# A change to a kernel

A Trainium2 kernel in raw Bass for eight cores. Each change is traced through the code before it is run; then its result is given, and at the end why.

## The inputs

From the reference program:

~~~python
kernel_name = 'mk_dlrm_tower_d1_rec_r8_030a97'
~~~

The reference program's inputs, by name, type and shape, before any split over the cores:

~~~text
dense_ctx: float32 [2048, 16]
ids: int32 [2048, 40]
tbl_0: float32 [12500, 32]
tbl_1: float32 [1250, 32]
tbl_2: float32 [12500, 32]
tbl_3: float32 [125000, 32]
tbl_4: float32 [1000, 32]
tbl_5: float32 [1250, 32]
tbl_6: float32 [12500, 32]
tbl_7: float32 [1250, 32]
tbl_8: float32 [125000, 32]
tbl_9: float32 [1000, 32]
tbl_10: float32 [1000, 32]
tbl_11: float32 [12500, 32]
tbl_12: float32 [1250, 32]
tbl_13: float32 [12500, 32]
tbl_14: float32 [1000, 32]
tbl_15: float32 [1250, 32]
tbl_16: float32 [1000, 32]
tbl_17: float32 [125000, 32]
tbl_18: float32 [12500, 32]
tbl_19: float32 [12500, 32]
tbl_20: float32 [12500, 32]
tbl_21: float32 [1250, 32]
tbl_22: float32 [12500, 32]
tbl_23: float32 [1000, 32]
tbl_24: float32 [1250, 32]
tbl_25: float32 [1250, 32]
tbl_26: float32 [1250, 32]
tbl_27: float32 [1000, 32]
tbl_28: float32 [12500, 32]
tbl_29: float32 [12500, 32]
tbl_30: float32 [12500, 32]
tbl_31: float32 [12500, 32]
tbl_32: float32 [1000, 32]
tbl_33: float32 [1000, 32]
tbl_34: float32 [12500, 32]
tbl_35: float32 [1000, 32]
tbl_36: float32 [12500, 32]
tbl_37: float32 [1250, 32]
tbl_38: float32 [1000, 32]
tbl_39: float32 [1000, 32]
W_top1: float32 [796, 512]
b_top1: float32 [512]
W_top2: float32 [512, 256]
b_top2: float32 [256]
W_top3: float32 [256, 1]
L0_rec_bilinear_matrices: float32 [780, 32, 32]
~~~

## The kernel

This version passes the check below. Parts that the changes do not touch are left out, as marked.

~~~python
from contextlib import ExitStack
import numpy as np
import concourse.bass as bass
from concourse import mybir
F32 = mybir.dt.float32
F32R = mybir.dt.float32r
I32 = mybir.dt.int32
ALU = mybir.AluOpType
ACT = mybir.ActivationFunctionType
AX = mybir.AxisListType
CORES = 8
NF = 40
E = 32
BATCH = 2048
B = BATCH // CORES
P = 128
TILES = B // P
NPAIR = NF * (NF - 1) // 2
DENSE = 16
H1, H2 = 512, 256
DIN = NPAIR + DENSE
BANK = 512
RUN = BANK // E
FAST = 256
M1, M2 = H1 // P, H2 // P
QUADS = P // E
DRING = 3
SRING = 3
TRING = 3
GMAX = 4
STACKS = 4
GROUPS = [(f, 4) for f in range(NF - 4, 0, -4)] + [(2, 2), (0, 2)]
NG = len(GROUPS)
CHUNKS = (16 * E,) * 5 + (64 * E, 51 * E)
NSEL = 5
UNIT = 2 * CHUNKS[0]
UNITS = NSEL * QUADS * CHUNKS[0] // UNIT
CUTS = 4
PIECES = [(c, n * x // cuts, n * (x + 1) // cuts)
          for c, n in enumerate(CHUNKS) for cuts in [1 if c < NSEL else CUTS] for x in range(cuts)]
NP = len(PIECES)
MLP = [("zt", 0)] + [("h1", m) for m in range(M1)] + [("h2", 0), ("y", 0)]
NMLP = len(MLP)
class Region:
    def __init__(self, b, j0=0, nj=0):
        self.b, self.j0, self.nj = b, j0, nj
        self.tail = b is None
        self.ii = [NF - 1] if self.tail else [2 * b, 2 * b + 1]
        self.n = NF // 2 if self.tail else 2 * nj
        self.kind = None
        self.z = self.w = None
        self.block = None
        self.off = None
    def runs(self):
        if self.tail:
            runs = [(NF - 1, a, min(RUN, self.n - a)) for a in range(0, self.n, RUN)]
        else:
            runs = [(i, x * self.nj, self.nj) for x, i in enumerate(self.ii)]
        return [(i, a * E, max(nj * E, FAST)) for i, a, nj in runs]
    def pairs(self):
        if self.tail:
            return [(NF - 1, j) for j in range(0, NF, 2)]
        return [(i, self.j0 + x + k) for x, i in enumerate(self.ii) for k in range(self.nj)]
class Plan:
    D_RUNS = (12, 15, 29, 31, 32)
    TAIL_AT = -11
    LATE_D = 2
    LOAD_AFTER = (-1, 0, -1, -1, 0, 1, -1, 0)
    TWO_SLOTS = 7
    POOL_BLK = (2, 3, 4)
    POOL_LEFT = (16, 16, 16)
    DVE_BLK = (0,)
    ACT_D = ((2,), (1, 2))
    ACT_PAIRS = 3
    URGENT = {"hi_w": -27.5, "lo_w": -11, "unit": 15, "save": 18, "hi": -7, "lo": 0, "tr": -34.5, "stack": -24,
              "mult": 28, "reduce": -36.5, "step": 0.5, "sum": 2, "bsum": -21, "mlp": 18.5, "mlp_save": -1,
              "pre": 13.5, "asum": -2}
    URGENT_LAST = {"hi_w": 32.5, "lo_w": -1, "unit": -5.5, "save": -22, "hi": -23.5, "lo": 2, "tr": -15,
                   "stack": -27.5, "mult": 8.5, "reduce": -4, "step": 2, "sum": 1, "bsum": -21, "mlp": 1,
                   "mlp_save": 6.5, "pre": -11.5, "asum": 3}
    NUDGE = {"step 62": -18, "sum 8 3": 15, "mlp 5 0": 12, "reduce 38": 12, "stack 1 6": 6, "hi 1 9": -6,
             "step 65": 6, "step 59": -3, "sum 7 14": -12, "sum 1 15": 6, "mult 53": -12, "lo_w 7": 6, "sum 3 16": -3}
    LOOK = 220
    ACT_FIXED, DVE_FIXED, SIGNAL, PASS = 60, 69, 350, 100
    GATHER_AT, GATHER = 7250, 1040
    LOAD_AT, LOAD = 4700, 730
    COPY_AT, COPY, COPY_AHEAD = 4510, 740, -11
    ACT_SUM = 214
    WARM = 34000
    def __init__(self):
        steps, run = [], 0
        blk, room = 0, P
        self.blk_n = [0]
# ... lines 94 to 119 left out
        r.kind = "D"
        steps.insert(len(steps) + self.TAIL_AT, r)
        self.steps = steps
        self.ns = ns = len(steps)
        self.end = TILES * ns
        self.nblk = len(self.blk_n)
        self.blk_z = [sum(self.blk_n[:k]) for k in range(self.nblk)]
        self.blk_first = [min(s for s, r in enumerate(steps) if r.block == k) for k in range(self.nblk)]
        self.blk_last = [max(s for s, r in enumerate(steps) if r.block == k) for k in range(self.nblk)]
        self.blk_steps = [[s for s, r in enumerate(steps) if r.block == k] for k in range(self.nblk)]
# ... lines 130 to 133 left out
        self.act_no = {g: x + 1 for x, g in enumerate(
            t * ns + self.d_steps[d] for t in range(TILES) for d in sorted(self.ACT_D[t]))}
        self.red_no = {g: x + 1 for x, g in enumerate(
            g for g in range(self.end) if (steps[g % ns].kind == "D" and g not in self.act_no) or
            (g >= (TILES - 1) * ns and steps[g % ns].block in self.DVE_BLK))}
        z = self.zd = sum(self.blk_n)
        late = self.d_steps[self.nd - self.LATE_D:]
        for s in self.d_steps:
# ... lines 142 to 160 left out
        self.rows = [None] * DIN
# ... lines 162 to 180 left out
            self.w_need.append([what for _, _, what in self.pieces[seen:need]])
            seen = max(seen, need)
        assert seen == len(self.pieces)
        of = {i: q for q, (f, n) in enumerate(GROUPS) for i in range(f, f + n)}
        self.x_need = [max(of[i] for i in r.ii) for r in steps]
        self.x_first = [min(s for s, r in enumerate(steps) if not r.tail and any(of[i] == q for i in r.ii))
                        for q in range(NG)]
        self.x_last = [max(s for s, r in enumerate(steps) if any(of[i] == q for i in r.ii)) for q in range(NG)]
        self.load_first = {}
        for q in range(NG):
            uses = [s for s, r in enumerate(steps) if any(of[j] == q for _, j in r.pairs())]
            self.load_first.setdefault(min(uses), []).append(q)
        self.rows_left = [E] * (TILES * self.nblk)
        for b, left in zip(self.POOL_BLK, self.POOL_LEFT):
            self.rows_left[self.nblk + b] = left
        for b in self.DVE_BLK:
            self.rows_left[(TILES - 1) * self.nblk + b] = 1
        counts = {"zt": self.kz, "h1": self.kc, "h2": M1 * M2, "y": M2}
        self.mlp_count = [counts[what] for what, _ in MLP]
        self.plan_orders()
    def plan_orders(self):
        steps, ns, nblk, end = self.steps, self.ns, self.nblk, self.end
        U = self.URGENT
        def gathered(t, q):
            f, n = GROUPS[q]
            return self.GATHER_AT + self.GATHER * (t * NF + NF - f)
# ... lines 207 to 212 left out
        done = {}
        copied = {}
        def when(what):
            kind = what[0]
            if kind == "gathered":
                return gathered(*what[1:])
            if kind == "loaded":
                return loaded[what[1]]
            if kind == "copied":
                c, q = what[1:]
                if c not in copied:
                    x = [when(("lo_w", x)) for x in range(NP) if PIECES[x][0] == c]
                    if c > NSEL:
                        x += [when(("copied", c - 1, QUADS - 1)), when(("unit", UNITS - 1))]
                    if None in x:
                        return None
                    copied[c] = max(x) + self.COPY_AT
                return copied[c] + self.COPY * CHUNKS[c] / CHUNKS[NSEL] * QUADS * (q + 1)
            if kind == "added":
                if what not in done:
                    g = what[1]
                    x = [when(("mult", g))]
                    y = [z for z in self.pool_steps if z < g]
                    if y:
                        x.append(when(("added", y[-1])))
                    if None in x:
                        return None
                    done[what] = max(x + [gathered(TILES - 1, NG - 1) - 1500]) + 150 + 2.1 * E // 2 * steps[g % ns].n
                return done[what]
            return done.get(what)
        self.pool_steps = [(TILES - 1) * ns + s for b in self.POOL_BLK for s in self.blk_steps[b]]
        def act(n):
            return n / 1.2 + self.ACT_FIXED
        def dve(n):
            return n / 0.96 + self.DVE_FIXED
# ... lines 248 to 251 left out
        kinds = {}
        def add(kind, what, engines, waits, urgency, t=0):
            lead = (self.URGENT_LAST if t else U)[kind] + self.NUDGE.get(" ".join(map(str, what)), 0)
            kinds.setdefault(kind, []).append((what, engines, waits, urgency + lead))
        for x, (c, lo, hi) in enumerate(PIECES):
            add("hi_w", ("hi_w", x), {"act": act(hi - lo) + 40}, [("loaded", x)], need_w[x])
# ... lines 258 to 261 left out
        for t in range(TILES):
            for q, (f, n) in enumerate(GROUPS):
                g, k = t * ns + self.x_first[q], t * NG + q
                old = [("tr",) + divmod(k - SRING, NG)] if k >= SRING else []
                add("hi", ("hi", t, q), {"act": act(n * E) + 40}, [("gathered", t, q)] + old, g, t)
                add("lo", ("lo", t, q), {"dve": dve(n * E)}, [("hi", t, q)], g, t)
                free = [("unit", UNITS - 1)] if f < 2 * QUADS and not t else []
                if t and q:
                    free.append(("step", self.x_last[q]))
                add("tr", ("tr", t, q), {"pe": n // 2 * self.PASS}, [("lo", t, q)] + free, g, t)
                add("stack", ("stack", t, q), {"act": 4 * act(n // 2 * P)}, [("tr", t, q)], g, t)
        def summed(g):
            if g not in self.act_no:
                return ("reduce", g)
            n = steps[g % ns].n
            return ("asum", g, (n - 1) // self.ACT_PAIRS * self.ACT_PAIRS)
        for g in range(end):
            t, s = divmod(g, ns)
            r = steps[s]
            waits = [("stack", t, self.x_need[s])]
            if t == 0:
                waits += [("save",) + w[1:] if w[0] == "unit" else ("copied",) + w[1:] for w in self.w_need[s]]
            add("step", ("step", g), {"pe": sum(c for _, _, c in r.runs()) / 2.4}, waits, g, t)
            waits = [("step", g)]
            if r.kind == "D":
                d = t * self.nd + self.d_index[s] - DRING
                if d >= 0:
                    waits.append(summed(d // self.nd * ns + self.d_steps[d % self.nd]))
                else:
                    waits += [("lo_w", x) for x in range(NSEL)]
            elif s == self.blk_first[r.block]:
                k = t * nblk + r.block
                if k == 1:
                    waits.append(("copied", NSEL, QUADS - 1))
                elif k > 1:
                    waits.append(("sum", k - 2, self.rows_left[k - 2] - 1))
            add("mult", ("mult", g), {"dve": dve(r.n * E)}, waits, g, t)
            if g in self.act_no:
                for x in range(0, r.n, self.ACT_PAIRS):
                    add("asum", ("asum", g, x), {"act": self.ACT_SUM * min(self.ACT_PAIRS, r.n - x)}, [("mult", g)], g, t)
            if g in self.red_no:
                add("reduce", ("reduce", g), {"dve": dve(r.n * E)}, [("mult", g)], g, t)
        for k in range(TILES * nblk - 1):
            t, b = divmod(k, nblk)
            rows = self.rows_left[k]
            by = (k + 2) // nblk * ns + self.blk_first[(k + 2) % nblk] if k + 2 < TILES * nblk else end
            for e in range(rows):
                last = t * ns + self.blk_last[b]
                by_whom = "reduce" if last in self.red_no else "added" if rows < E else "mult"
                waits = [(by_whom, last), ("bsum", k - 1)][:1 + (k > 0)] if e == 0 else []
                add("sum", ("sum", k, e), {"pe": self.PASS}, waits,
                    last + 2 + (by - last - 2) * (e + 1) / rows, t)
            add("bsum", ("bsum", k), {"act": act(P)}, [("sum", k, rows - 1)], by, t)
        for x, (what, m) in enumerate(MLP):
            g = ns + U["mlp"] * (x + 1) / len(MLP)
            for c in range(self.mlp_count[x]):
                waits = []
                if c == 0:
                    waits = [("mlp_save", x - 1)] if x else []
                    if what == "zt":
                        waits += [summed(s) for s in self.d_steps]
                    if what == "h1":
                        waits += [("bsum", nblk - 1)]
                add("mlp", ("mlp", x, c), {"pe": self.PASS * (1 if what == "zt" else 2)}, waits, g - U["mlp"])
            add("mlp_save", ("mlp_save", x), {"act": act(P) * (M2 if what in ("zt", "h2") else 1)},
                [("mlp", x, self.mlp_count[x] - 1)], g)
        for c in range(nblk - 1):
            add("pre", ("pre", c), {"pe": 2 * M1 * self.PASS}, [("bsum", (TILES - 1) * nblk + c)], end + c)
        free = {"act": 4700, "dve": 1000, "pe": 5000}
        self.order = {e: [] for e in free}
        self.slot, self.before = {}, {}
# ... lines 333 to 337 left out
        def slot_of(what):
            best = None
            for x in slots:
                t = 0 if used[x] is None else when(("save" if used[x][0] == "unit" else "mult", used[x][1]))
                if t is not None and (best is None or t < best[0]):
                    best = (t, x)
            return best
# ... lines 345 to 403 left out
def build_tower(nc, args, out, plan):
    steps, ns, nd, nblk = plan.steps, plan.ns, plan.nd, plan.nblk
    kc, kz = plan.kc, plan.kz
    ndmax = max(r.n for r in steps if r.kind == "D")
    tables = [args[f"tbl_{f}"] for f in range(NF)]
    ids, dense = args["ids"], args["dense_ctx"]
    out_rows = out.rearrange("(t b) o -> t (o b)", b=P)
    last = TILES - 1
    with ExitStack() as ctx:
        def sb(name, shape, dt=F32):
            return ctx.enter_context(nc.sbuf_tensor(name, shape, dt))
        def psum(name, shape, dt=F32):
            return ctx.enter_context(nc.psum_tensor(name, shape, dt))
        def sem(name):
            return ctx.enter_context(nc.semaphore(name))
        w_stack = sb("w_stack", [P, NPAIR * E], F32R)
        x_stack = sb("x_stack", [P, (NF + GMAX) * P], F32R)
        prod_blk = [sb(f"prod_blk{k}", [P, E * P]) for k in range(2)]
        prod_d = sb("prod_d", [P, DRING, ndmax * E])
        emb = [sb(f"emb{t}", [P, NF * E]) for t in range(TILES)]
        split = sb("split", [P, SRING, GMAX, 2, E])
        idx = [sb(f"idx{t}", [P, NF], I32) for t in range(TILES)]
        z = [sb(f"z{t}", [P, plan.nz]) for t in range(TILES)]
        zt = [sb(f"zt{t}", [P, kc, P]) for t in range(TILES)]
# ... lines 428 to 435 left out
        ident = sb("ident", [P, P])
        t_ps = psum("t_ps", [P, TRING, 2 * BANK])
        side_ps = psum("side_ps", [P, BANK])
        sum_ps = psum("sum_ps", [P, BANK])[:, 0:P]
# ... lines 440 to 443 left out
        piece_split = [sem(f"piece_split{x}") for x in range(NP)]
# ... lines 445 to 450 left out
        idx_in = [sem(f"idx_in{t}") for t in range(TILES)]
        dense_in = sem("dense_in")
        gathered = [[[sem(f"gathered{t}_{q}_{h}") for h in range(2)] for q in range(NG)] for t in range(TILES)]
        hi_done = sem("hi_done")
        lo_done = sem("lo_done")
        stack_tr = sem("stack_tr")
        stack_ready = sem("stack_ready")
        t_ready = sem("t_ready")
        prod_done = sem("prod_done")
        dsum_done = sem("dsum_done")
# ... lines 461 to 470 left out
        h2_end_act = sem("h2_end_act")
        h2_end_dve = sem("h2_end_dve")
        act_summed = sem("act_summed")
        pool_added = sem("pool_added")
        pool_summed = sem("pool_summed")
        y_end_done = sem("y_end_done")
        y_end_saved = sem("y_end_saved")
        y_stored = sem("y_stored")
# ... lines 479 to 491 left out
            raw.append(a[:, 0:n])
            lo_part.append(a[:, 0:n].bitcast(F32R))
            hi_part.append(a[:, n:2 * n].bitcast(F32R))
        sel = x_stack[:, 0:2 * QUADS * P].rearrange("p (q h m) -> p q h m", h=2, m=P)
        def rows_of(t, q):
            f, n = GROUPS[q]
            return emb[t][:, f * E:(f + n) * E].rearrange("p (f e) -> p f e", e=E)
        def split_of(t, q):
            return split[:, (t * NG + q) % SRING, 0:GROUPS[q][1], :, :]
        def pairs_of(r, t, slot):
            if r.tail:
                xj = emb[t][:, :].rearrange("p (b two e) -> p b two e", two=2, e=E)[:, :, 0, :]
                return t_ps[:, slot, 0:r.n * E].rearrange("p (n e) -> p n e", e=E), xj
            w = emb[t][:, r.j0 * E:(r.j0 + r.nj) * E]
            xj = bass.AP(w.tensor, w.offset, [list(w.ap[0]), [E, 2], [E, r.nj], [1, E]])
            tv = t_ps[:, slot, :].rearrange("p (two n e) -> p two n e", two=2, e=E)
            return tv[:, :, 0:r.nj, :], xj
        def blk_view(k):
            return prod_blk[k % 2][:, :].rearrange("p (e n) -> p e n", n=P)
        def blk_z(k):
            b = k - last * nblk
            return emb[0][:, b * P:b * P + plan.blk_n[b]]
        def x_col(i, t):
            return (i + (GMAX if i >= NF - GMAX and t == 1 else 0)) * P
        h1_end = [t_ps[:, plan.free_slot, x * BANK:x * BANK + M1 // 2 * P] for x in range(2)]
        busy = [x for x in range(TRING) if x != plan.free_slot]
        h2_end = [t_ps[:, busy[0], x * BANK:x * BANK + P] for x in range(M2)]
        y_end = t_ps[0:1, busy[1], 0:P]
        block = ctx.enter_context(nc.Block())
        @block.sync
        def _(sp):
            def load_piece(x):
                c, a, b = PIECES[x]
                sp.dma_start(raw[c][:, a:b], args[f"w_chunk{c}"][:, a:b]).then_inc(piece_in[x], 16)
            def copy_chunk(c):
                for x, (of, _, _) in enumerate(PIECES):
                    if of == c:
                        sp.wait_ge(piece_split[x], 1)
                n = CHUNKS[c]
                for q in range(QUADS):
                    col = plan.chunk_at[c] + q * n
                    for quad in range(QUADS):
                        part = hi_part[c] if quad < QUADS // 2 else lo_part[c]
                        sp.dma_start(w_stack[quad * E:(quad + 1) * E, col:col + n].bitcast(F32),
                                     part[q * E:(q + 1) * E, :].bitcast(F32)).then_inc(copied[c][q], 16)
            sp.dma_start(idx[0][:, :], ids[0:P, :]).then_inc(idx_in[0], 16)
            for x in range(NSEL):
                load_piece(x)
            sp.dma_start(idx[1][:, :], ids[P:2 * P, :]).then_inc(idx_in[1], 16)
            for x in range(NSEL, NP):
                q = plan.LOAD_AFTER[x - NSEL]
                if q >= 0:
                    for h in range(2):
                        sp.wait_ge(gathered[0][q][h], 16 * GROUPS[q][1] // 2)
                load_piece(x)
            copy_chunk(NSEL)
            sp.wait_ge(unit_made, UNITS)
            copy_chunk(NSEL + 1)
            zc = plan.z_dense - plan.zd
            for t in range(TILES):
                sp.dma_start(z[t][:, zc:zc + DENSE], dense[t * P:(t + 1) * P, :]).then_inc(dense_in, 16)
            for q in range(QUADS):
                sp.wait_ge(copied[NSEL + 1][q], 16 * QUADS)
            for c, (a, m) in enumerate(plan.kchunks):
                sp.dma_start(w1[0:m, c, :], args["w1"][a:a + m, :]).then_inc(w1_in, 16)
            sp.dma_start(w2[:, :, :], args["W_top2"].rearrange("(k p) n -> p k n", p=P)).then_inc(consts_in, 16)
            sp.dma_start(w3[:, :], args["w3"]).then_inc(consts_in, 16)
            sp.dma_start(b1[:, :], args["b1"]).then_inc(consts_in, 16)
            sp.dma_start(b2[:, :], args["b2"]).then_inc(consts_in, 16)
        @block.gpsimd
        def _(pool):
            for t in range(TILES):
                pool.wait_ge(idx_in[t], 16)
                if t == last:
                    for c in range(NSEL):
                        pool.wait_ge(piece_split[c], 1)
                for q, (f0, n) in enumerate(GROUPS):
                    for x, f in enumerate(range(f0 + n - 1, f0 - 1, -1)):
                        if x >= 2:
                            pool.wait_ge(gathered[t][q][x % 2], 16 * (x // 2))
                        elif t or q:
                            before_t, before_q = (t, q - 1) if q else (t - 1, NG - 1)
                            pool.wait_ge(gathered[before_t][before_q][x], 16 * GROUPS[before_q][1] // 2)
                        pool.indirect_dma_start(
                            out=emb[t][:, f * E:(f + 1) * E], out_offset=None, in_=tables[f],
                            in_offset=bass.IndirectOffsetOnAxis(ap=idx[t][:, f:f + 1], axis=0),
                        ).then_inc(gathered[t][q][x % 2], 16)
            adds = 0
            for b, left in zip(plan.POOL_BLK, plan.POOL_LEFT):
                blk = blk_view(last * nblk + b)
                for x in range(0, len(plan.blk_steps[b]), 2):
                    some = plan.blk_steps[b][x:x + 2]
                    h, mine = E // 2, {}
                    while h >= left:
                        for s in some:
                            a, n = steps[s].off, steps[s].n
                            if h == E // 2:
                                pool.wait_ge(prod_done, last * ns + s + 1)
                            else:
                                pool.wait_ge(pool_added, mine[s])
                            m = pool.tensor_tensor(blk[:, 0:h, a:a + n], blk[:, 0:h, a:a + n],
                                                   blk[:, h:2 * h, a:a + n], ALU.add)
                            if h == left:
                                m.then_inc(pool_summed, 1)
                            else:
                                m.then_inc(pool_added, 1)
                                adds += 1
                                mine[s] = adds
                        h //= 2
        @block.scalar
        def _(act):
            act.dma_start(ident[:, :], args["ident"]).then_inc(ident_in, 16)
            act.wait_ge(ident_in, 16)
            act.wait_ge(sel_zero, 1)
# ... lines 606 to 675 left out
            def save_z(c):
                rows = plan.kchunks[c][1]
                act.wait_ge(z_end_tr, c - nblk + 1)
                act.copy(zt[last][0:rows, c, :],
                         side_ps[0:rows, (c - nblk) * P:(c - nblk + 1) * P]).then_inc(z_end_saved, 1)
# ... lines 681 to 691 left out
            act.wait_ge(y_end_done, 1)
            act.copy(y_row[last][:, :], y_end).then_inc(y_end_saved, 1)
            act.wait_ge(y_end_saved, 1)
            act.dma_start(out_rows[last:last + 1, :], y_row[last][:, :]).then_inc(y_stored, 16)
            act.wait_ge(y_stored, 16 * TILES)
        @block.vector
        def _(dve):
            dve.memset(sel.bitcast(F32), 0.0).then_inc(sel_zero, 1)
            def reduce(g):
                t, b = divmod(g, ns)
                r = steps[b]
                dve.wait_ge(prod_done, g + 1)
                if r.kind == "P":
                    k = t * nblk + r.block
                    part = prod_blk[k % 2][:, r.off * E:(r.off + r.n) * E].rearrange("p (n e) -> p n e", e=E)
                    dve.tensor_reduce(blk_z(k)[:, r.off:r.off + r.n], part, AX.X, ALU.add).then_inc(dsum_done, 1)
                    return
                k = plan.d_index[b]
                dve.tensor_reduce(z[t][:, r.z - plan.zd:r.z - plan.zd + r.n],
                                  prod_d[:, (t * nd + k) % DRING, 0:r.n * E].rearrange("p (n e) -> p n e", e=E),
                                  AX.X, ALU.add).then_inc(dsum_done, 1)
            for what, *n in plan.order["dve"]:
                if what == "lo_w":
# ... lines 715 to 717 left out
                    dve.tensor_tensor(lo_part[c][:, a:b], raw[c][:, a:b], hi_part[c][:, a:b].bitcast(F32),
                                      ALU.subtract).then_inc(piece_split[x], 1)
                elif what == "save":
                    u, = n
                    dve.wait_ge(unit_made, u + 1)
                    dve.tensor_copy(w_stack[:, u * UNIT:(u + 1) * UNIT],
                                    t_ps[:, plan.slot["unit", u], 0:UNIT]).then_inc(unit_saved[u], 1)
                elif what == "lo":
                    t, q = n
                    for h in range(2):
                        dve.wait_ge(gathered[t][q][h], 16 * GROUPS[q][1] // 2)
                    dve.wait_ge(hi_done, t * NG + q + 1)
                    part = split_of(t, q)
                    dve.tensor_tensor(part[:, :, 1, :], rows_of(t, q), part[:, :, 0, :],
# ... lines 732 to 734 left out
                else:
                    g, = n
                    t, s = divmod(g, ns)
                    r = steps[s]
                    for q in plan.load_first.get(s, []):
                        for h in range(2):
                            dve.wait_ge(gathered[t][q][h], 16 * GROUPS[q][1] // 2)
                    dve.wait_ge(t_ready, g + 1)
                    tv, xj = pairs_of(r, t, plan.slot["step", g])
                    if r.kind == "P":
                        k = t * nblk + r.block
                        if s == plan.blk_first[r.block]:
                            if k == 1:
                                for q in range(QUADS):
                                    dve.wait_ge(copied[NSEL][q], 16 * QUADS)
                            elif k > 1:
                                dve.wait_ge(bsum_done, k - 1)
                        if g in plan.red_no:
                            dst = prod_blk[k % 2][:, r.off * E:(r.off + r.n) * E].rearrange(
                                "p (two n e) -> p two n e", two=2, e=E)
                        else:
                            dst = blk_view(k)[:, :, r.off:r.off + r.n].rearrange("p e (two n) -> p two n e", two=2)
                    else:
                        k = t * nd + plan.d_index[s]
                        if k == 0:
                            for c in range(NSEL):
                                dve.wait_ge(piece_split[c], 1)
                        if k >= DRING:
                            before, d = divmod(k - DRING, nd)
                            before = before * ns + plan.d_steps[d]
                            if before in plan.act_no:
                                dve.wait_ge(act_summed, plan.act_no[before])
                            else:
                                dve.wait_ge(dsum_done, plan.red_no[before])
                        dst = prod_d[:, k % DRING, 0:r.n * E]
                        if r.tail:
                            dst = dst.rearrange("p (n e) -> p n e", e=E)
                        else:
                            dst = dst.rearrange("p (two n e) -> p two n e", two=2, e=E)
                    dve.tensor_tensor(dst, tv, xj, ALU.mult).then_inc(prod_done, 1)
            dve.wait_ge(h1_end_done, 2)
            for m in range(M1 // 2, M1):
                dve.tensor_scalar(h1t[:, m, :], h1_end[1][:, (m - M1 // 2) * P:(m - M1 // 2 + 1) * P],
                                  b1[:, m:m + 1], 0.0, ALU.add, ALU.max).then_inc(h1_end_dve, 1)
            dve.wait_ge(h2_end_done, 2)
            dve.tensor_scalar(h2t[:, 1, :], h2_end[1], b2[:, 1:2], 0.0, ALU.add, ALU.max).then_inc(h2_end_dve, 1)
        @block.tensor
        def _(pe):
            pe.wait_ge(ident_in, 16)
            def sum_block(k, lo, hi):
                n = plan.blk_n[k % nblk]
                left = plan.rows_left[k]
                done = k // nblk * ns + plan.blk_last[k % nblk]
                if lo == 0:
                    if done in plan.red_no:
                        pe.wait_ge(dsum_done, plan.red_no[done])
                    elif left < E:
                        pe.wait_ge(pool_summed, sum(len(plan.blk_steps[x]) for x in plan.POOL_BLK if x <= k - nblk))
                    pe.wait_ge(prod_done, done + 1)
                    if k:
                        pe.wait_ge(bsum_saved, k)
                for e in range(lo, hi):
                    part = blk_z(k) if done in plan.red_no else blk_view(k)[:, e, 0:n]
                    m = pe.matmul(sum_ps[0:n, :], part, ident[:, :],
                                  start=(e == 0), stop=(e == left - 1), is_transpose=True)
                if hi == left:
                    m.then_inc(bsum_done, 1)
            def layer1_end(x, c):
                n = plan.kchunks[c][1]
                first, stop = x * M1 // 2, (x + 1) * M1 // 2
                for m in range(first, stop):
                    i = pe.matmul(h1_end[x][:, (m - first) * P:(m - first + 1) * P], w1[0:n, c, m * P:(m + 1) * P],
                                  zt[last][0:n, c, :], start=(c == 0 and m == first),
                                  stop=(c == kc - 1 and m == stop - 1))
                return i
            def wait_slot(what):
                if plan.before[what]:
                    kind, n = plan.before[what]
                    if kind == "unit":
                        pe.wait_ge(unit_saved[n], 1)
                    else:
                        pe.wait_ge(prod_done, n + 1)
            pe.wait_ge(sel_ready, 2)
            groups = stages = 0
            for what, *n in plan.order["pe"]:
# ... lines 820 to 898 left out
                else:
                    c, = n
                    pe.wait_ge(prod_done, plan.free_after + 1)
                    pe.wait_ge(bsum_saved, last * nblk + c + 1)
                    for x in range(2):
                        layer1_end(x, c)
            def turn_z(c):
                a, n = plan.kchunks[c]
                pe.matmul(side_ps[0:n, (c - nblk) * P:(c - nblk + 1) * P], z[last][:, a - plan.zd:a - plan.zd + n],
                          ident[:, :], start=True, stop=True, is_transpose=True).then_inc(z_end_tr, 1)
            pe.wait_ge(mlp_saved, NMLP)
            pe.wait_ge(stack_ready, STACKS * TILES * NG)
            pe.wait_ge(dsum_done, sum(y < last * ns + plan.d_steps[nd - plan.LATE_D] for y in plan.red_no))
            if plan.act_no:
                pe.wait_ge(act_summed, len(plan.act_no))
            turn_z(nblk)
            sum_block(TILES * nblk - 1, 0, plan.rows_left[TILES * nblk - 1])
            pe.wait_ge(z_end_saved, 1)
            for x in range(2):
                layer1_end(x, nblk)
            pe.wait_ge(dsum_done, plan.red_no[last * ns + plan.d_steps[nd - 1]])
            turn_z(nblk + 1)
            pe.wait_ge(bsum_saved, TILES * nblk)
            for x in range(2):
                layer1_end(x, nblk - 1)
            pe.wait_ge(z_end_saved, 2)
            for x in range(2):
                layer1_end(x, nblk + 1).then_inc(h1_end_done, 1)
            pe.wait_ge(prod_done, TILES * ns)
            for k in range(M1):
                if k < M1 // 2:
# ... lines 930 to 941 left out
def kernel(**inputs):
    from concourse import bacc
    from concourse.bass_utils import run_bass_kernel_spmd
    plan = Plan()
    def number(i, j):
        i, j = min(i, j), max(i, j)
        return i * (2 * NF - i - 1) // 2 + (j - i - 1)
    w_bil = np.asarray(inputs["L0_rec_bilinear_matrices"])[[number(*p) for p in plan.w_pairs]]
    swapped = np.array([i > j for i, j in plan.w_pairs])
    w_bil[swapped] = w_bil[swapped].transpose(0, 2, 1)
    w_bil = w_bil.transpose(1, 0, 2).reshape(E, NPAIR * E)
    w1_rows = [NPAIR + k - plan.z_dense if r is None else number(*r) for k, r in enumerate(plan.rows)]
    host = {
        "dense_ctx": np.asarray(inputs["dense_ctx"]),
        "ids": np.asarray(inputs["ids"]),
# ... lines 957 to 971 left out
    for name, a in host.items():
# ... lines 973 to 975 left out
        args[name] = nc.dram_tensor(f"in_{name}", shape, mybir.dt.from_np(a.dtype), kind="ExternalInput").ap()
    out = nc.dram_tensor("out_y", (B, 1), F32, kind="ExternalOutput").ap()
# ... lines 978 to 980 left out
        mine = dict(shared)
# ... lines 982 to 987 left out
~~~

## The check

Each version is built for the chip and then run in the instruction-level simulator with its race detector on. The run must end, and the outputs must be finite and agree with the reference within bounds. A version can fail by a data race, a semaphore race, a deadlock, NaN or inf, wrong values, a read of memory that it has not written, or a refusal by the build. The simulator fills memory that was never written with NaN and refuses most reads of bytes that still belong to an earlier tile.

## Change 1, to the kernel above

~~~diff
--- before.py
+++ after.py
@@ -28,6 +28,8 @@
 SRING = 3
 TRING = 3
 GMAX = 4
+AHEAD = 2
+XRING = 5
 STACKS = 4
 GROUPS = [(f, 4) for f in range(NF - 4, 0, -4)] + [(2, 2), (0, 2)]
 NG = len(GROUPS)
@@ -67,9 +69,6 @@
     LATE_D = 2
     LOAD_AFTER = (-1, 0, -1, -1, 0, 1, -1, 0)
     TWO_SLOTS = 7
-    POOL_BLK = (2, 3, 4)
-    POOL_LEFT = (16, 16, 16)
-    DVE_BLK = (0,)
     ACT_D = ((2,), (1, 2))
     ACT_PAIRS = 3
     URGENT = {"hi_w": -27.5, "lo_w": -11, "unit": 15, "save": 18, "hi": -7, "lo": 0, "tr": -34.5, "stack": -24,
@@ -78,11 +77,10 @@
     URGENT_LAST = {"hi_w": 32.5, "lo_w": -1, "unit": -5.5, "save": -22, "hi": -23.5, "lo": 2, "tr": -15,
                    "stack": -27.5, "mult": 8.5, "reduce": -4, "step": 2, "sum": 1, "bsum": -21, "mlp": 1,
                    "mlp_save": 6.5, "pre": -11.5, "asum": 3}
-    NUDGE = {"step 62": -18, "sum 8 3": 15, "mlp 5 0": 12, "reduce 38": 12, "stack 1 6": 6, "hi 1 9": -6,
-             "step 65": 6, "step 59": -3, "sum 7 14": -12, "sum 1 15": 6, "mult 53": -12, "lo_w 7": 6, "sum 3 16": -3}
+    NUDGE = {}
     LOOK = 220
     ACT_FIXED, DVE_FIXED, SIGNAL, PASS = 60, 69, 350, 100
-    GATHER_AT, GATHER = 7250, 1040
+    GATHER_AT, GATHER = 6500, 1600
     LOAD_AT, LOAD = 4700, 730
     COPY_AT, COPY, COPY_AHEAD = 4510, 740, -11
     ACT_SUM = 214
@@ -134,8 +132,7 @@
         self.act_no = {g: x + 1 for x, g in enumerate(
             t * ns + self.d_steps[d] for t in range(TILES) for d in sorted(self.ACT_D[t]))}
         self.red_no = {g: x + 1 for x, g in enumerate(
-            g for g in range(self.end) if (steps[g % ns].kind == "D" and g not in self.act_no) or
-            (g >= (TILES - 1) * ns and steps[g % ns].block in self.DVE_BLK))}
+            g for g in range(self.end) if steps[g % ns].kind == "D" and g not in self.act_no)}
         z = self.zd = sum(self.blk_n)
         late = self.d_steps[self.nd - self.LATE_D:]
         for s in self.d_steps:
@@ -181,7 +178,7 @@
             self.w_need.append([what for _, _, what in self.pieces[seen:need]])
             seen = max(seen, need)
         assert seen == len(self.pieces)
-        of = {i: q for q, (f, n) in enumerate(GROUPS) for i in range(f, f + n)}
+        self.group_of = of = {i: q for q, (f, n) in enumerate(GROUPS) for i in range(f, f + n)}
         self.x_need = [max(of[i] for i in r.ii) for r in steps]
         self.x_first = [min(s for s, r in enumerate(steps) if not r.tail and any(of[i] == q for i in r.ii))
                         for q in range(NG)]
@@ -190,14 +187,11 @@
         for q in range(NG):
             uses = [s for s, r in enumerate(steps) if any(of[j] == q for _, j in r.pairs())]
             self.load_first.setdefault(min(uses), []).append(q)
-        self.rows_left = [E] * (TILES * self.nblk)
-        for b, left in zip(self.POOL_BLK, self.POOL_LEFT):
-            self.rows_left[self.nblk + b] = left
-        for b in self.DVE_BLK:
-            self.rows_left[(TILES - 1) * self.nblk + b] = 1
         counts = {"zt": self.kz, "h1": self.kc, "h2": M1 * M2, "y": M2}
         self.mlp_count = [counts[what] for what, _ in MLP]
         self.plan_orders()
+    def x_slot(self, t, q):
+        return TILES + (t * (NG - 1) + q - 1) % XRING if q else t
     def plan_orders(self):
         steps, ns, nblk, end = self.steps, self.ns, self.nblk, self.end
         U = self.URGENT
@@ -216,6 +210,8 @@
             kind = what[0]
             if kind == "gathered":
                 return gathered(*what[1:])
+            if kind == "spread":
+                return gathered(*what[1:]) + 2000
             if kind == "loaded":
                 return loaded[what[1]]
             if kind == "copied":
@@ -228,19 +224,8 @@
                         return None
                     copied[c] = max(x) + self.COPY_AT
                 return copied[c] + self.COPY * CHUNKS[c] / CHUNKS[NSEL] * QUADS * (q + 1)
-            if kind == "added":
-                if what not in done:
-                    g = what[1]
-                    x = [when(("mult", g))]
-                    y = [z for z in self.pool_steps if z < g]
-                    if y:
-                        x.append(when(("added", y[-1])))
-                    if None in x:
-                        return None
-                    done[what] = max(x + [gathered(TILES - 1, NG - 1) - 1500]) + 150 + 2.1 * E // 2 * steps[g % ns].n
-                return done[what]
             return done.get(what)
-        self.pool_steps = [(TILES - 1) * ns + s for b in self.POOL_BLK for s in self.blk_steps[b]]
+        of = self.group_of
         def act(n):
             return n / 1.2 + self.ACT_FIXED
         def dve(n):
@@ -265,9 +250,14 @@
                 old = [("tr",) + divmod(k - SRING, NG)] if k >= SRING else []
                 add("hi", ("hi", t, q), {"act": act(n * E) + 40}, [("gathered", t, q)] + old, g, t)
                 add("lo", ("lo", t, q), {"dve": dve(n * E)}, [("hi", t, q)], g, t)
-                free = [("unit", UNITS - 1)] if f < 2 * QUADS and not t else []
-                if t and q:
-                    free.append(("step", self.x_last[q]))
+                free = []
+                if q:
+                    ring = t * (NG - 1) + q - 1
+                    if ring >= XRING:
+                        old_t, old_q = divmod(ring - XRING, NG - 1)
+                        free.append(("step", old_t * ns + self.x_last[old_q + 1]))
+                    elif ring >= XRING - 2:
+                        free.append(("unit", UNITS - 1))
                 add("tr", ("tr", t, q), {"pe": n // 2 * self.PASS}, [("lo", t, q)] + free, g, t)
                 add("stack", ("stack", t, q), {"act": 4 * act(n // 2 * P)}, [("tr", t, q)], g, t)
         def summed(g):
@@ -282,7 +272,7 @@
             if t == 0:
                 waits += [("save",) + w[1:] if w[0] == "unit" else ("copied",) + w[1:] for w in self.w_need[s]]
             add("step", ("step", g), {"pe": sum(c for _, _, c in r.runs()) / 2.4}, waits, g, t)
-            waits = [("step", g)]
+            waits = [("step", g), ("spread", t, of[min(j for _, j in r.pairs())])]
             if r.kind == "D":
                 d = t * self.nd + self.d_index[s] - DRING
                 if d >= 0:
@@ -294,7 +284,7 @@
                 if k == 1:
                     waits.append(("copied", NSEL, QUADS - 1))
                 elif k > 1:
-                    waits.append(("sum", k - 2, self.rows_left[k - 2] - 1))
+                    waits.append(("sum", k - 2, E - 1))
             add("mult", ("mult", g), {"dve": dve(r.n * E)}, waits, g, t)
             if g in self.act_no:
                 for x in range(0, r.n, self.ACT_PAIRS):
@@ -303,12 +293,11 @@
                 add("reduce", ("reduce", g), {"dve": dve(r.n * E)}, [("mult", g)], g, t)
         for k in range(TILES * nblk - 1):
             t, b = divmod(k, nblk)
-            rows = self.rows_left[k]
+            rows = E
             by = (k + 2) // nblk * ns + self.blk_first[(k + 2) % nblk] if k + 2 < TILES * nblk else end
             for e in range(rows):
                 last = t * ns + self.blk_last[b]
-                by_whom = "reduce" if last in self.red_no else "added" if rows < E else "mult"
-                waits = [(by_whom, last), ("bsum", k - 1)][:1 + (k > 0)] if e == 0 else []
+                waits = [("mult", last), ("bsum", k - 1)][:1 + (k > 0)] if e == 0 else []
                 add("sum", ("sum", k, e), {"pe": self.PASS}, waits,
                     last + 2 + (by - last - 2) * (e + 1) / rows, t)
             add("bsum", ("bsum", k), {"act": act(P)}, [("sum", k, rows - 1)], by, t)
@@ -417,10 +406,11 @@
         def sem(name):
             return ctx.enter_context(nc.semaphore(name))
         w_stack = sb("w_stack", [P, NPAIR * E], F32R)
-        x_stack = sb("x_stack", [P, (NF + GMAX) * P], F32R)
+        x_stack = sb("x_stack", [P, (TILES + XRING) * GMAX * P], F32R)
         prod_blk = [sb(f"prod_blk{k}", [P, E * P]) for k in range(2)]
         prod_d = sb("prod_d", [P, DRING, ndmax * E])
         emb = [sb(f"emb{t}", [P, NF * E]) for t in range(TILES)]
+        emb_e = [sb(f"emb_e{t}", [P, E * NF]) for t in range(TILES)]
         split = sb("split", [P, SRING, GMAX, 2, E])
         idx = [sb(f"idx{t}", [P, NF], I32) for t in range(TILES)]
         z = [sb(f"z{t}", [P, plan.nz]) for t in range(TILES)]
@@ -451,6 +441,7 @@
         idx_in = [sem(f"idx_in{t}") for t in range(TILES)]
         dense_in = sem("dense_in")
         gathered = [[[sem(f"gathered{t}_{q}_{h}") for h in range(2)] for q in range(NG)] for t in range(TILES)]
+        spread = sem("spread")
         hi_done = sem("hi_done")
         lo_done = sem("lo_done")
         stack_tr = sem("stack_tr")
@@ -471,8 +462,6 @@
         h2_end_act = sem("h2_end_act")
         h2_end_dve = sem("h2_end_dve")
         act_summed = sem("act_summed")
-        pool_added = sem("pool_added")
-        pool_summed = sem("pool_summed")
         y_end_done = sem("y_end_done")
         y_end_saved = sem("y_end_saved")
         y_stored = sem("y_stored")
@@ -492,7 +481,7 @@
             raw.append(a[:, 0:n])
             lo_part.append(a[:, 0:n].bitcast(F32R))
             hi_part.append(a[:, n:2 * n].bitcast(F32R))
-        sel = x_stack[:, 0:2 * QUADS * P].rearrange("p (q h m) -> p q h m", h=2, m=P)
+        sel = x_stack[:, (TILES + XRING) * GMAX * P - 2 * QUADS * P:].rearrange("p (q h m) -> p q h m", h=2, m=P)
         def rows_of(t, q):
             f, n = GROUPS[q]
             return emb[t][:, f * E:(f + n) * E].rearrange("p (f e) -> p f e", e=E)
@@ -502,17 +491,20 @@
             if r.tail:
                 xj = emb[t][:, :].rearrange("p (b two e) -> p b two e", two=2, e=E)[:, :, 0, :]
                 return t_ps[:, slot, 0:r.n * E].rearrange("p (n e) -> p n e", e=E), xj
+            if r.kind == "P":
+                w = emb_e[t][:, r.j0:r.j0 + r.nj]
+                xj = bass.AP(w.tensor, w.offset, [list(w.ap[0]), [1, 2], [NF, E], [1, r.nj]])
+                tv = t_ps[:, slot, :].rearrange("p (two c) -> p two c", two=2)[:, :, 0:r.nj * E]
+                return tv.rearrange("p two (e n) -> p two e n", e=E), xj
             w = emb[t][:, r.j0 * E:(r.j0 + r.nj) * E]
             xj = bass.AP(w.tensor, w.offset, [list(w.ap[0]), [E, 2], [E, r.nj], [1, E]])
             tv = t_ps[:, slot, :].rearrange("p (two n e) -> p two n e", two=2, e=E)
             return tv[:, :, 0:r.nj, :], xj
         def blk_view(k):
             return prod_blk[k % 2][:, :].rearrange("p (e n) -> p e n", n=P)
-        def blk_z(k):
-            b = k - last * nblk
-            return emb[0][:, b * P:b * P + plan.blk_n[b]]
         def x_col(i, t):
-            return (i + (GMAX if i >= NF - GMAX and t == 1 else 0)) * P
+            q = plan.group_of[i]
+            return (plan.x_slot(t, q) * GMAX + i - GROUPS[q][0]) * P
         h1_end = [t_ps[:, plan.free_slot, x * BANK:x * BANK + M1 // 2 * P] for x in range(2)]
         busy = [x for x in range(TRING) if x != plan.free_slot]
         h2_end = [t_ps[:, busy[0], x * BANK:x * BANK + P] for x in range(M2)]
@@ -560,44 +552,31 @@
             sp.dma_start(b2[:, :], args["b2"]).then_inc(consts_in, 16)
         @block.gpsimd
         def _(pool):
-            for t in range(TILES):
-                pool.wait_ge(idx_in[t], 16)
-                if t == last:
-                    for c in range(NSEL):
-                        pool.wait_ge(piece_split[c], 1)
-                for q, (f0, n) in enumerate(GROUPS):
-                    for x, f in enumerate(range(f0 + n - 1, f0 - 1, -1)):
-                        if x >= 2:
-                            pool.wait_ge(gathered[t][q][x % 2], 16 * (x // 2))
-                        elif t or q:
-                            before_t, before_q = (t, q - 1) if q else (t - 1, NG - 1)
-                            pool.wait_ge(gathered[before_t][before_q][x], 16 * GROUPS[before_q][1] // 2)
-                        pool.indirect_dma_start(
-                            out=emb[t][:, f * E:(f + 1) * E], out_offset=None, in_=tables[f],
-                            in_offset=bass.IndirectOffsetOnAxis(ap=idx[t][:, f:f + 1], axis=0),
-                        ).then_inc(gathered[t][q][x % 2], 16)
-            adds = 0
-            for b, left in zip(plan.POOL_BLK, plan.POOL_LEFT):
-                blk = blk_view(last * nblk + b)
-                for x in range(0, len(plan.blk_steps[b]), 2):
-                    some = plan.blk_steps[b][x:x + 2]
-                    h, mine = E // 2, {}
-                    while h >= left:
-                        for s in some:
-                            a, n = steps[s].off, steps[s].n
-                            if h == E // 2:
-                                pool.wait_ge(prod_done, last * ns + s + 1)
-                            else:
-                                pool.wait_ge(pool_added, mine[s])
-                            m = pool.tensor_tensor(blk[:, 0:h, a:a + n], blk[:, 0:h, a:a + n],
-                                                   blk[:, h:2 * h, a:a + n], ALU.add)
-                            if h == left:
-                                m.then_inc(pool_summed, 1)
-                            else:
-                                m.then_inc(pool_added, 1)
-                                adds += 1
-                                mine[s] = adds
-                        h //= 2
+            def turn_rows(t, f):
+                q = plan.group_of[f]
+                x = GROUPS[q][0] + GROUPS[q][1] - 1 - f
+                pool.wait_ge(gathered[t][q][x % 2], 16 * (x // 2 + 1))
+                pool.tensor_copy(emb_e[t][:, :].rearrange("p (e f) -> p e f", f=NF)[:, :, f],
+                                 emb[t][:, f * E:(f + 1) * E]).then_inc(spread, 1)
+            def gather(t, f):
+                q = plan.group_of[f]
+                x = GROUPS[q][0] + GROUPS[q][1] - 1 - f
+                pool.indirect_dma_start(
+                    out=emb[t][:, f * E:(f + 1) * E], out_offset=None, in_=tables[f],
+                    in_offset=bass.IndirectOffsetOnAxis(ap=idx[t][:, f:f + 1], axis=0),
+                ).then_inc(gathered[t][q][x % 2], 16)
+            fields = [(t, f) for t in range(TILES) for f in range(NF - 1, -1, -1)]
+            for k, (t, f) in enumerate(fields):
+                if f == NF - 1:
+                    pool.wait_ge(idx_in[t], 16)
+                    if t == last:
+                        for c in range(NSEL):
+                            pool.wait_ge(piece_split[c], 1)
+                gather(t, f)
+                if k >= AHEAD:
+                    turn_rows(*fields[k - AHEAD])
+            for k in range(len(fields) - AHEAD, len(fields)):
+                turn_rows(*fields[k])
         @block.scalar
         def _(act):
             act.dma_start(ident[:, :], args["ident"]).then_inc(ident_in, 16)
@@ -701,11 +680,6 @@
                 t, b = divmod(g, ns)
                 r = steps[b]
                 dve.wait_ge(prod_done, g + 1)
-                if r.kind == "P":
-                    k = t * nblk + r.block
-                    part = prod_blk[k % 2][:, r.off * E:(r.off + r.n) * E].rearrange("p (n e) -> p n e", e=E)
-                    dve.tensor_reduce(blk_z(k)[:, r.off:r.off + r.n], part, AX.X, ALU.add).then_inc(dsum_done, 1)
-                    return
                 k = plan.d_index[b]
                 dve.tensor_reduce(z[t][:, r.z - plan.zd:r.z - plan.zd + r.n],
                                   prod_d[:, (t * nd + k) % DRING, 0:r.n * E].rearrange("p (n e) -> p n e", e=E),
@@ -737,8 +711,7 @@
                     t, s = divmod(g, ns)
                     r = steps[s]
                     for q in plan.load_first.get(s, []):
-                        for h in range(2):
-                            dve.wait_ge(gathered[t][q][h], 16 * GROUPS[q][1] // 2)
+                        dve.wait_ge(spread, t * NF + NF - GROUPS[q][0])
                     dve.wait_ge(t_ready, g + 1)
                     tv, xj = pairs_of(r, t, plan.slot["step", g])
                     if r.kind == "P":
@@ -749,11 +722,7 @@
                                     dve.wait_ge(copied[NSEL][q], 16 * QUADS)
                             elif k > 1:
                                 dve.wait_ge(bsum_done, k - 1)
-                        if g in plan.red_no:
-                            dst = prod_blk[k % 2][:, r.off * E:(r.off + r.n) * E].rearrange(
-                                "p (two n e) -> p two n e", two=2, e=E)
-                        else:
-                            dst = blk_view(k)[:, :, r.off:r.off + r.n].rearrange("p e (two n) -> p two n e", two=2)
+                        dst = blk_view(k)[:, :, r.off:r.off + r.n].rearrange("p e (two n) -> p two e n", two=2)
                     else:
                         k = t * nd + plan.d_index[s]
                         if k == 0:
@@ -783,21 +752,14 @@
             pe.wait_ge(ident_in, 16)
             def sum_block(k, lo, hi):
                 n = plan.blk_n[k % nblk]
-                left = plan.rows_left[k]
-                done = k // nblk * ns + plan.blk_last[k % nblk]
                 if lo == 0:
-                    if done in plan.red_no:
-                        pe.wait_ge(dsum_done, plan.red_no[done])
-                    elif left < E:
-                        pe.wait_ge(pool_summed, sum(len(plan.blk_steps[x]) for x in plan.POOL_BLK if x <= k - nblk))
-                    pe.wait_ge(prod_done, done + 1)
+                    pe.wait_ge(prod_done, k // nblk * ns + plan.blk_last[k % nblk] + 1)
                     if k:
                         pe.wait_ge(bsum_saved, k)
                 for e in range(lo, hi):
-                    part = blk_z(k) if done in plan.red_no else blk_view(k)[:, e, 0:n]
-                    m = pe.matmul(sum_ps[0:n, :], part, ident[:, :],
-                                  start=(e == 0), stop=(e == left - 1), is_transpose=True)
-                if hi == left:
+                    m = pe.matmul(sum_ps[0:n, :], blk_view(k)[:, e, 0:n], ident[:, :],
+                                  start=(e == 0), stop=(e == E - 1), is_transpose=True)
+                if hi == E:
                     m.then_inc(bsum_done, 1)
             def layer1_end(x, c):
                 n = plan.kchunks[c][1]
@@ -912,7 +874,7 @@
             if plan.act_no:
                 pe.wait_ge(act_summed, len(plan.act_no))
             turn_z(nblk)
-            sum_block(TILES * nblk - 1, 0, plan.rows_left[TILES * nblk - 1])
+            sum_block(TILES * nblk - 1, 0, E)
             pe.wait_ge(z_end_saved, 1)
             for x in range(2):
                 layer1_end(x, nblk)
@@ -950,6 +912,12 @@
     swapped = np.array([i > j for i, j in plan.w_pairs])
     w_bil[swapped] = w_bil[swapped].transpose(0, 2, 1)
     w_bil = w_bil.transpose(1, 0, 2).reshape(E, NPAIR * E)
+    for r in plan.steps:
+        if r.kind == "P":
+            for x in range(2):
+                a = (r.w + x * r.nj) * E
+                run = w_bil[:, a:a + r.nj * E].reshape(E, r.nj, E)
+                w_bil[:, a:a + r.nj * E] = run.transpose(0, 2, 1).reshape(E, r.nj * E)
     w1_rows = [NPAIR + k - plan.z_dense if r is None else number(*r) for k, r in enumerate(plan.rows)]
     host = {
         "dense_ctx": np.asarray(inputs["dense_ctx"]),
~~~

### Trace

1. The hunks, in order.
- Constants: AHEAD = 2 and XRING = 5 are added. POOL_BLK, POOL_LEFT and DVE_BLK go, NUDGE becomes empty, and the GATHER estimates move.
- `red_no` keeps only D steps. `group_of` becomes an attribute, `rows_left` goes, and `x_slot` is new.
- Planner: "spread" replaces "added", `tr` gets ring waits, and `mult` waits on spread.
- Memory: `x_stack` becomes 7 x 4 x 128 columns. `emb_e` (two of [128, 1280]) and semaphore `spread` are new, `pool_added` and `pool_summed` go, and `sel` moves to the end of `x_stack`.
- Views: `pairs_of` gets an e-major P branch, `blk_z` goes, and `x_col` uses slots.
- Pool: the gather loop is rewritten with `gather` and `turn_rows`, and the fold adds go.
- DVE: mult waits on `spread`, and `dst` for P is e-major. The P reduce goes.
- PE: `sum_block` always sums 32 rows.
- Host: P weight runs are transposed to e-major.

2. Space. `x_stack` goes from 44 x 128 x 4 = 22528 bytes per partition to 3584 x 4 = 14336. `emb_e` adds 2 x 5120 = 10240. Net growth is 2048 bytes. Some allocations are in omitted lines, so the total cannot be formed.

3. Does the x ring overwrite live columns? GROUPS has 9 four-field groups plus two of two, so NG = 11 and the ring index runs from 0 to 19. Group 0 has slots 0 and 1. Index 0 gets slot 2, index 4 gets slot 6, index 5 gets slot 2 again, and index 19 gets slot 6.
`sel` starts at 3584 - 1024 = 2560, which is slots 5 and 6, first taken by indices 3 and 4. These carry `elif ring >= XRING - 2: free.append(("unit", UNITS - 1))`. Index 5 waits for the last step of index 0's group, and index 19 for index 14's.
Those waits place `tr` behind the readers in the PE order. The Trainium skill's TensorE page says MATMULs start and complete in program order. A `tr` completion therefore covers the earlier reads, provided the copy into `x_stack` follows `tr`; that code is omitted. No fault is visible here. Step order and the list scheduler are partly omitted, so a planning cycle cannot be judged.

4. Are the P operands consistent? For a region with nj = 16, PE writes 512 columns per run, now ordered e*16 + n by the host transpose. `tv` takes `[:, :, 0:r.nj * E]` and splits it as `(e n)`. `xj` steps [1,2], [40,32], [1,16] from j0, so it reads emb_e[e*40 + j0 + x + n], which is field j0+x+n and matches `pairs()`. The last field reached is 39, inside the row.
`dst` is `"p e (two n) -> p two e n"`, also matching in shape [128, 2, 32, nj]. The host slice `(r.w + x * r.nj) * E` transposes each run in place, so chunk positions do not change. D regions keep their layout on both sides. Values agree.

5. Who writes `emb_e` before DVE reads it? `turn_rows` copies field f to every 40th element and increments `spread` by 1. DVE waits `t * NF + NF - GROUPS[q][0]`. For t=0, q=0 that is 4, covering fields 39 to 36. For t=1, q=10 it is 80, the total of the 80 copies. The counts agree with the descending order. A [128,32] SBUF copy is an operation that GpSimd performs, and each core reads and writes only its own partitions. What remains is whether `emb` itself has landed when the copy reads it.

6. The gather semaphores. The old loop had `if x >= 2: pool.wait_ge(gathered[t][q][x % 2], 16 * (x // 2))` before issuing, so two gathers on one semaphore were never in flight together. The new loop does `gather(t, f)` and then, from k = 2, `turn_rows(*fields[k - AHEAD])`. Trips by hand for t = 0:
- k=0: field 39, x=0, gather on gathered[0][0][0]. No turn.
- k=1: field 38, x=1, gather on gathered[0][0][1]. No turn.
- k=2: field 37, x=2, gather on gathered[0][0][0]. Then `turn_rows(0, 39)` waits gathered[0][0][0] >= 16.
- k=3: field 36, x=3, gather on gathered[0][0][1]. Then `turn_rows(0, 38)` waits gathered[0][0][1] >= 16.
- k=4: field 35, group 1, x=0, on another semaphore. Then `turn_rows(0, 37)` waits for 32.

7. Is something between k=0 and k=2 ordering field 39's completion before field 37's issue? At k=0 the only Pool wait is `pool.wait_ge(idx_in[t], 16)`. At k=1 there is none. At k=2 the gather is issued first and the wait on 16 comes afterwards. Hence gathers 39 and 37 are both in flight with +16 each on one semaphore when the wait for 16 is posted.

8. Could the shared queue make this safe? Both gathers are issued from GpSimd. The skill's DMA page says each of the 16 engines posts its own +1, that engines finish independently, and that two DMAs in flight on one semaphore let a threshold pass early. Engine completions of field 37 can fill the 16 while part of field 39 is missing. `turn_rows(0, 39)` would then read emb[0] columns 1248 to 1279 stale on some partitions. Queue order does not close the question, since no completion order across engines is given.

9. A middle trip and the last ones. Field 17 of t=0 lies in group f=16, so x = 19 - 17 = 2. It shares half 0 with field 19 and is issued before `turn_rows(0, 19)`. The pattern repeats in every four-field group. In the final pairs (2,2) and (0,2), x is only 0 or 1, so each half carries one gather and the wait for 16 is exact. Nine groups per tile are affected, the first at the start of the kernel. Waits for the full total, such as DVE's `16 * GROUPS[q][1] // 2` = 32, are unaffected, as is the x=2 wait for 32.

10. The rest. The removed Pool adds leave no printed wait on `pool_summed`. `sum_block` waits on `prod_done` for the block's last step, and `start` and `stop` span rows 0 to 31. `bsum_done` is raised at hi == E. With `blk_z` gone, emb[0] is no longer overwritten late. No second fault appears in the printed lines.

11. Weighing. The ring, the layouts and the `spread` counts hold. The gather semaphore is certain by construction: on every schedule the wait for 16 in `turn_rows(0, 39)` has two unordered DMAs able to meet it. The stale read of `emb` is its consequence and depends on timing. The semaphore race is expected to be reported first, at the first four-field group.

Verdict before the run: it fails with a semaphore race (chance of passing: 10 in 100).

### Result

The version failed with a semaphore race.

~~~text
SemaphoreRace: Pool (I-146) waits for semaphore $166 gathered0_0_0 >= 16, which can be met by Pool (I-138) (incremented it to 16) and also by Pool (I-144) (incremented it to 32): on hardware the wait may pass after either.
~~~

## Why change 1 failed

Another version passed the same check. Against the failing version:

~~~diff
--- before.py
+++ after.py
@@ -552,10 +552,11 @@
             sp.dma_start(b2[:, :], args["b2"]).then_inc(consts_in, 16)
         @block.gpsimd
         def _(pool):
-            def turn_rows(t, f):
+            def landed(t, f):
                 q = plan.group_of[f]
                 x = GROUPS[q][0] + GROUPS[q][1] - 1 - f
                 pool.wait_ge(gathered[t][q][x % 2], 16 * (x // 2 + 1))
+            def turn_rows(t, f):
                 pool.tensor_copy(emb_e[t][:, :].rearrange("p (e f) -> p e f", f=NF)[:, :, f],
                                  emb[t][:, f * E:(f + 1) * E]).then_inc(spread, 1)
             def gather(t, f):
@@ -572,10 +573,13 @@
                     if t == last:
                         for c in range(NSEL):
                             pool.wait_ge(piece_split[c], 1)
+                if k >= AHEAD:
+                    landed(*fields[k - AHEAD])
                 gather(t, f)
                 if k >= AHEAD:
                     turn_rows(*fields[k - AHEAD])
             for k in range(len(fields) - AHEAD, len(fields)):
+                landed(*fields[k])
                 turn_rows(*fields[k])
         @block.scalar
         def _(act):
~~~

In a four-field group, fields x=0 and x=2 add 16 each to `gathered[t][q][0]`, and x=1 and x=3 to `[1]`. The failing loop runs `gather(t, f)` and only then `turn_rows(*fields[k - AHEAD])`, whose first instruction is `pool.wait_ge(gathered[t][q][x % 2], 16 * (x // 2 + 1))`. For t=0 the trip k=2 issues field 37 and then waits for 16 on behalf of field 39. Both gathers can be in flight then, with no wait between their issues, so either can supply the 16. The message names this: wait I-146, increments I-138 (to 16) and I-144 (to 32).

The earlier kernel was protected by `if x >= 2: pool.wait_ge(gathered[t][q][x % 2], 16 * (x // 2))`, placed before the gather.

The repair splits out `landed` and calls it before `gather(t, f)`. Field 37 is then issued only after field 39's 16 has fully arrived, so one gather at a time is in flight per semaphore. This is a cure.

The deciding rule is in the message and in the Trainium skill's DMA page: two DMAs in flight on one semaphore can pass a threshold before the first has fully landed. A chip could be harmed: `tensor_copy` would spread stale rows of `emb` (not run).

The trace in hindsight. Steps 6 to 8 decided it: k=2 issues field 37 before the wait for 16, and no completion order across engines closes the gap. The message names the same semaphore and counts. Recounted: 11 groups, ring indices 0 to 19, `sel` from column 2560, `spread` totals 4 and 80, and 2048 bytes of growth all hold.

Step 3 rested partly on the omitted copy into `x_stack` and the omitted scheduler. The later passing version leaves the ring, `emb_e` layout and host transpose as they were, so in the check it settles those doubts, and the space sum of step 2. No second fault was named.

To carry over. When a rewritten gather loop moves a completion wait relative to the next issue, list the DMAs that share each semaphore and check that, where a wait counts only the earlier one, the later one's increment is ordered after that wait or after the earlier one's increment.
